# A change to a kernel

A Trainium2 kernel in Tile for eight cores. Each change is traced through the code before it is run; then its result is given, and at the end why.

## The inputs

From the reference program:

~~~python
kernel_name = 'mk_perceiver_d1_seqx_r4_761e1c'
~~~

The reference program's inputs, by name, type and shape, before any split over the cores:

~~~text
x: bfloat16 [2, 256, 256]
ctx_1024: bfloat16 [2, 4096, 256]
L0_xattn_w_q: bfloat16 [256, 256]
L0_xattn_w_kv: bfloat16 [256, 32]
L0_xattn_w_concat: bfloat16 [256, 256]
L0_attn_W_qkv: bfloat16 [256, 3072]
L0_attn_b_qkv: bfloat16 [3072]
L0_attn_W_out: bfloat16 [1024, 256]
L0_attn_b_out: bfloat16 [256]
L0_ffn_gate_w: bfloat16 [16, 256]
L0_ffn_gate_bias: bfloat16 [16]
L0_ffn_Wg: bfloat16 [16, 128, 256]
L0_ffn_Wu: bfloat16 [16, 128, 256]
L0_ffn_Wd: bfloat16 [16, 256, 128]
L0_ffn_Ws_g: bfloat16 [256, 256]
L0_ffn_Ws_u: bfloat16 [256, 256]
L0_ffn_Ws_d: bfloat16 [256, 256]
~~~

## The kernel

This version passes the check below. Lines that stand in the diff are not repeated here, as marked.

~~~python
import concourse.bass as bass
import concourse.tile as tile
from concourse import mybir
from concourse.masks import make_identity
BF = mybir.dt.bfloat16
F32 = mybir.dt.float32
ACT = mybir.ActivationFunctionType
ALU = mybir.AluOpType
AX = mybir.AxisListType
ET = mybir.EngineType
ALL = [list(range(8))]
R8 = ("core_a", "core_b", "hbm")
R4 = ("core_b", "hbm")
def input_shard_spec():
    return {
        "x": ("core_a", R4, None),
        "ctx_1024": ("core_a", R4, None),
        "L0_ffn_Wg": (R8, None, None),
        "L0_ffn_Wu": (R8, None, None),
        "L0_ffn_Wd": (R8, None, None),
        "L0_ffn_Ws_g": (R8, None),
        "L0_ffn_Ws_u": (R8, None),
        "L0_ffn_Ws_d": (R8, None),
    }
VW = 17
WG, WU, WD, WSG, WSU, WSD, WTOT = 0, 512, 1024, 1536, 1600, 1664, 1728
def kernel(tc, ins, outs):
    nc = tc.nc
    V, S, G, T, SP = nc.vector, nc.scalar, nc.gpsimd, nc.tensor, nc.sync
    mm = T.matmul
    with (
        tc.sbuf_pool(name="c", bufs=1) as cp,
        tc.sbuf_pool(name="w", bufs=3) as wp,
        tc.psum_pool(name="ps", bufs=1) as pp,
        tc.manual_schedule(engines={ET.PE, ET.Activation, ET.DVE, ET.Pool, ET.SP}),
    ):
        def tl(shape, dt, name):
            return cp.tile(shape, dt, name=name)
        def bk(bank, name, dt=F32, n=1):
            return pp.tile([128, (512 if dt == F32 else 1024) * n], dt, offset=2048 * bank, name=name)
        x_in = tl([64, 256], BF, "x_in")
        ctx = tl([128, 8, 256], BF, "ctx")
        wq = tl([128, 2, 256], BF, "wq")
        wkv = tl([128, 2, 32], BF, "wkv")
        csrc = ins["ctx_1024"][0].rearrange("(p c) d -> p c d", c=8)
        SP.dma_start(out=x_in[:], in_=ins["x"][0])
        S.dma_start(out=ctx[:, 0:2, :], in_=csrc[:, 0:2, :])
        SP.dma_start(out=wkv[:], in_=ins["L0_xattn_w_kv"].rearrange("(c p) n -> p c n", p=128))
        S.dma_start(out=ctx[:, 2:4, :], in_=csrc[:, 2:4, :])
        SP.dma_start(out=wq[:], in_=ins["L0_xattn_w_q"].rearrange("(c p) n -> p c n", p=128))
        SP.dma_start(out=ctx[:, 4:8, :], in_=csrc[:, 4:8, :])
        wnat = tl([128, 3, 2, 256], BF, "wnat")
        wdn = tl([128, 2, 2, 128], BF, "wdn")
        wsn = tl([32, 3, 256], BF, "wsn")
        SP.dma_start(out=wnat[:, 0], in_=ins["L0_ffn_Wg"].rearrange("e i h -> i e h"))
        SP.dma_start(out=wnat[:, 1], in_=ins["L0_ffn_Wu"].rearrange("e i h -> i e h"))
        for e in range(2):
            SP.dma_start(out=wdn[:, e], in_=ins["L0_ffn_Wd"][e].rearrange("(c p) i -> p c i", p=128))
        for n, nm in enumerate(("g", "u", "d")):
            SP.dma_start(out=wsn[:, n], in_=ins["L0_ffn_Ws_" + nm][:, :])
        wqkv = tl([128, 2, 3072], BF, "wqkv")
        wqs = ins["L0_attn_W_qkv"].rearrange("(c p) n -> p c n", p=128)
        SP.dma_start(out=wqkv[:, :, 1024:2048], in_=wqs[:, :, 1024:2048])
        wc = tl([128, 2, 256], BF, "wc")
        for hf in range(2):
            SP.dma_start(out=wc[64 * hf:64 * hf + 64], in_=ins["L0_xattn_w_concat"][128 * hf:128 * hf + 128].rearrange("(t p) n -> p t n", t=2))
        wout = tl([128, 8, 256], BF, "wout")
        SP.dma_start(out=wout[:], in_=ins["L0_attn_W_out"].rearrange("(k p) n -> p k n", p=128))
        bq = tl([128, 8], BF, "bq")
        bv = tl([128, 8], BF, "bv")
        bo = tl([1, 256], BF, "bo")
        gw = tl([16, 256], BF, "gw")
        gb = tl([1, 16], BF, "gb")
        bqkv = ins["L0_attn_b_qkv"]
        with nc.allow_non_contiguous_dma(reason="small bias"):
            SP.dma_start(out=bq[:], in_=bqkv[0:1024].rearrange("(k p) -> p k", p=128))
            SP.dma_start(out=bv[:], in_=bqkv[2048:3072].rearrange("(k p) -> p k", p=128))
# ... lines 78 to 85 stand in the diff
        ident = tl([128, 128], BF, "ident")
        make_identity(nc, ident[:])
        G.memset(mhalf[:], -0.5)
        mask = tl([128, 4, 2], BF, "mask")
# ... lines 90 to 96 stand in the diff
        ones1 = tl([1, 64], BF, "ones1")
        G.memset(ones1[:], 1.0)
        vs = tl([128, 2, 16, 65], BF, "vs")
        G.memset(vs[:, :, :, 64:65], 1.0)
        idx = tl([64, 16], F32, "idx")
        G.iota(idx[:], pattern=[[1, 16]], base=0, channel_multiplier=0, allow_small_or_imprecise_dtypes=True)
        g8 = tl([64, 8], F32, "g8")
        G.memset(g8[:], -1e30)
        def pe_warm(dst, n):
            for _ in range(n):
                mm(dst, lhsT=zer[:, 0:128], rhs=zer[:, 0:dst.shape[-1]], start=True, stop=True, skip_group_check=True)
        wz = bk(4, "wz")
        pe_warm(wz[:, 0:512], 6)
        st = tl([64, 6], F32, "st")
        mv = tl([64, 2], F32, "mv")
        V.bn_stats(out=st[:], in_=x_in[:])
        V.bn_aggr(out=mv[:], in_=st[:])
        ve = tl([64, 1], F32, "ve")
        V.tensor_scalar(out=ve[:], in0=mv[:, 1:2], scalar1=1e-5, scalar2=None, op0=ALU.add)
        rs = tl([64, 1], F32, "rs")
        G.tensor_tensor(out=rs[:], in0=ve[:], in1=mhalf[0:64, 0:1], op=ALU.pow)
        xn = tl([64, 256], BF, "xn")
        V.tensor_scalar(out=xn[:], in0=x_in[:], scalar1=mv[:, 0:1], scalar2=rs[:], op0=ALU.subtract, op1=ALU.mult)
# ... lines 120 to 126 stand in the diff
                for c in range(2):
                    T.transpose(ps[:, (c * 2 + k) * 128:(c * 2 + k + 1) * 128], ctx[:, 2 * p + k, c * 128:(c + 1) * 128], ident[:])
            eng(ctxT[:, :, p * 256:(p + 1) * 256], ps[:, 0:512].rearrange("p (c k) -> p c k", c=2))
        def ctx_K(p, eng, bank):
# ... lines 131 to 137 stand in the diff
                for c in range(2):
                    mm(vps_[0][:, ch * 16:(ch + 1) * 16], lhsT=ctxT[:, c, ch * 128:(ch + 1) * 128], rhs=wkv[:, c, 16:32], start=(ch == 0 and c == 0), stop=(c == 1), skip_group_check=True)
        ctx_T(0, S.copy, 0)
        tps = bk(5, "tps1", BF)
        for c in range(2):
            T.transpose(tps[:, c * 64:(c + 1) * 64], xn[:, c * 128:(c + 1) * 128], ident[0:64, 0:64])
        xnT = tl([128, 2, 64], BF, "xnT")
        V.tensor_copy(xnT[:].rearrange("p c f -> p (c f)"), tps[:, 0:128])
        ctx_T(1, S.copy, 1)
        qps = bk(6, "qps")
        for hf in range(2):
            for c in range(2):
                mm(qps[:, hf * 64:(hf + 1) * 64], lhsT=wq[:, c, hf * 128:(hf + 1) * 128], rhs=xnT[:, c, :], start=(c == 0), stop=(c == 1))
        ctx_K(0, S.copy, 7)
        Qbd = tl([128, 2, 8, 64], BF, "Qbd")
        for hf in range(2):
            V.tensor_tensor(
                out=Qbd[:, hf],
# ... lines 156 to 172 stand in the diff
            if i >= NIT:
                return
            sps[i] = bk(2 * (i % 2), f"sps{i}", F32, 2)
            for u, (c, hf) in enumerate(units[i]):
                mm(sps[i][:, u * 512:(u + 1) * 512], lhsT=kt(c), rhs=Qbd[:, hf].rearrange("p a b -> p (a b)"), start=True, stop=True)
        def do_exp(i):
            Pt[i] = wp.tile([128, 1024], BF, name=f"P{i}", tag="P", bufs=4)
            S.activation(Pt[i][:], sps[i][:], ACT.Exp, scale=0.25)
        def do_PV(i):
            for u, (c, hf) in enumerate(units[i]):
                for rb in range(4):
                    j = hf * 4 + rb
                    mm(
                        ops_[0][:, j * VW:(j + 1) * VW], lhsT=Pt[i][:, (u * 4 + rb) * 128:(u * 4 + rb + 1) * 128], rhs=vt(c),
# ... lines 187 to 202 stand in the diff
        ops_[0] = bk(4, "ops")
        tb = [0]
        def pt(name, dt=BF):
            tb[0] ^= 1
            return bk(5 + tb[0], name, dt)
        bg = {}
        def at(i):
            def deco(f):
# ... lines 211 to 218 stand in the diff
                cc.wait_inc(cc.sems[0], n, acquire=[dst])
# ... lines 220 to 252 stand in the diff
            ps = pt(f"wps{m}")
            for e in range(2):
                for c in range(2):
# ... lines 256 to 266 stand in the diff
                for c in range(2):
                    k = n * 2 + c
                    T.transpose(ps[:, k * 32:(k + 1) * 32], wsn[:, n, c * 128:(c + 1) * 128], ident[0:32, 0:32])
            V.tensor_copy(wt[:, WSG:WSG + 192], ps[:, 0:192])
            gather(wall[:], wt[:], "w")
            for m, off in ((0, WSG), (1, WSU)):
# ... lines 273 to 287 stand in the diff
        wcc = tl([128, 2, 256], BF, "wcc")
        woutc = tl([128, 8, 256], BF, "woutc")
        boc = tl([1, 256], BF, "boc")
        wmean = tl([128, 10], F32, "wmean")
        bmean = tl([1, 1], F32, "bmean")
        @at(12)
        def _():
            V.tensor_scalar(out=xc[:], in0=x_in[:], scalar1=mv[:, 0:1], scalar2=None, op0=ALU.subtract)
            V.tensor_copy(xch[:], xc[:])
            V.tensor_tensor(out=xcl[:], in0=xc[:], in1=xch[:], op=ALU.subtract)
        @at(18)
        def _():
            V.reduce_sum(out=wmean[:, 0:2], in_=wc[:], axis=AX.X)
            V.tensor_scalar(out=wmean[:, 0:2], in0=wmean[:, 0:2], scalar1=1.0 / 256, scalar2=None, op0=ALU.mult)
            for t in range(2):
                V.tensor_scalar(out=wcc[:, t], in0=wc[:, t], scalar1=wmean[:, t:t + 1], scalar2=None, op0=ALU.subtract)
        def wo_mean(k4):
            V.reduce_sum(out=wmean[:, 2 + k4 * 4:6 + k4 * 4], in_=wout[:, 4 * k4:4 * k4 + 4], axis=AX.X)
            V.tensor_scalar(out=wmean[:, 2 + k4 * 4:6 + k4 * 4], in0=wmean[:, 2 + k4 * 4:6 + k4 * 4], scalar1=1.0 / 256, scalar2=None, op0=ALU.mult)
            for k in range(4 * k4, 4 * k4 + 4):
                V.tensor_scalar(out=woutc[:, k], in0=wout[:, k], scalar1=wmean[:, 2 + k:3 + k], scalar2=None, op0=ALU.subtract)
        at(19)(lambda: wo_mean(0))
        at(21)(lambda: wo_mean(1))
# ... lines 311 to 326 stand in the diff
            V.tensor_scalar(out=gwc[:], in0=gw[:], scalar1=gm1[:], scalar2=None, op0=ALU.subtract)
        @at(24)
        def _():
            acc[0] = bk(7, "acc")
            a = acc[0]
            for c in range(2):
                mm(a[:, c * 64:(c + 1) * 64], lhsT=xch[:, c * 128:(c + 1) * 128], rhs=ident[0:64, 0:64], start=(c == 0), stop=False, skip_group_check=True)
            for c in range(2):
                mm(a[:, c * 64:(c + 1) * 64], lhsT=xcl[:, c * 128:(c + 1) * 128], rhs=ident[0:64, 0:64], start=False, stop=False, skip_group_check=True)
            mm(a[0:64, 128:384], lhsT=ident[0:64, 0:64], rhs=x_in[:], start=False, stop=False, skip_group_check=True)
        def const_c(ks):
            for k in ks:
                for c in range(2):
                    mm(acc[0][:, c * 64:(c + 1) * 64], lhsT=woutc[:, k, c * 128:(c + 1) * 128], rhs=bv[:, k:k + 1].to_broadcast([128, 64]), start=False, stop=False, skip_group_check=True)
        def const_r(ks):
            for k in ks:
# ... lines 343 to 365 stand in the diff
            if i == 1:
                do_PV(0)
            if i >= 1:
                do_PV(i)
# ... lines 370 to 387 stand in the diff
        on = tl([128, 8, 16], BF, "on")
# ... lines 389 to 395 stand in the diff
            for t in range(2):
                mm(x1ps[:, c * 64:(c + 1) * 64], lhsT=wcc[:, t, c * 128:(c + 1) * 128], rhs=oT[:, t * 64:(t + 1) * 64], start=False, stop=(t == 1), skip_group_check=True)
        x1T = tl([128, 2, 64], BF, "x1T")
# ... lines 399 to 436 stand in the diff
                for j in range(4 * hf, 4 * hf + 4):
                    for hp in range(2):
                        mm(
                            gps[c][hp][:, j * 64:(j + 1) * 64],
                            lhsT=wkT[64 * hp:64 * hp + 64, j, c * 128:(c + 1) * 128],
                            rhs=QS[64 * hp:64 * hp + 64, j, :], start=True, stop=True, skip_group_check=True,
                        )
# ... lines 444 to 455 stand in the diff
                mm(vkp[:, kc_:kc_ + 1], lhsT=sqk[:, c, 2 * kc_:2 * kc_ + 2, :].rearrange("p r f -> p (r f)"), rhs=onesm[:, 0:1], start=(c == 0), stop=(c == 1), skip_group_check=True)
        vk = tl([128, 2], F32, "vk")
# ... lines 458 to 483 stand in the diff
                col = (jj % 4) * 65
                for par in range(2):
                    h = par * 8 + jj
                    pc = (h % 2) * 512 + (h // 2) * 64
                    for kc_ in range(2):
# ... lines 489 to 499 stand in the diff
                V.tensor_copy(o2T[:, 2 * aa:2 * aa + 2, :].rearrange("p a b -> p (a b)"), ps[:, 0:256])
            else:
                S.copy(o2T[:, 2 * aa:2 * aa + 2, :].rearrange("p a b -> p (a b)"), ps[:, 0:256])
        for aa in range(2):
            for J in range(2 * aa, 2 * aa + 2):
                for par in range(2):
                    for c in range(2):
# ... lines 507 to 533 stand in the diff
        V.scalar_tensor_tensor(out=sfc[:], in0=th[:], scalar=0.5, in1=gb5[:], op0=ALU.mult, op1=ALU.add)
        s4 = sfc[:].rearrange("p (g e) -> p g e", e=4)
        pr = tl([64, 4, 6], F32, "pr")
        V.tensor_tensor(out=pr[:, :, 0:2], in0=s4[:, :, 0:2], in1=s4[:, :, 2:4], op=ALU.add)
        V.tensor_tensor(out=pr[:, :, 2:5], in0=s4[:, :, 0:3], in1=s4[:, :, 1:4], op=ALU.add)
        V.tensor_tensor(out=pr[:, :, 5:6], in0=s4[:, :, 0:1], in1=s4[:, :, 3:4], op=ALU.add)
        sc = tl([64, 16], F32, "sc")
        V.tensor_scalar(out=sc[:], in0=th[:], scalar1=0.5, scalar2=0.5, op0=ALU.mult, op1=ALU.add)
        V.tensor_reduce(out=g8[:, 0:4], in_=pr[:], op=ALU.max, axis=AX.X)
        gm = tl([64, 8], F32, "gm")
        V.max(out=gm[:], in_=g8[:])
        pen = tl([64, 4], F32, "pen")
        V.tensor_scalar(out=pen[:], in0=g8[:, 0:4], scalar1=gm[:, 1:2], scalar2=-1e30, op0=ALU.is_lt, op1=ALU.mult)
        msk = tl([64, 16], F32, "msk")
        V.tensor_tensor(out=msk[:].rearrange("p (g e) -> p g e", e=4), in0=s4, in1=pen[:].rearrange("p (g o) -> p g o", o=1).to_broadcast([64, 4, 4]), op=ALU.add)
        em = tl([64, 8], F32, "em")
        V.max(out=em[:], in_=msk[:])
        cw = tl([64, 16], F32, "cw")
        sm = tl([64, 1], F32, "sm")
        V.scalar_tensor_tensor(out=cw[:], in0=msk[:], scalar=em[:, 3:4], in1=sc[:], op0=ALU.is_ge, op1=ALU.mult, accum_out=sm[:])
        V.tensor_scalar(out=sm[:], in0=sm[:], scalar1=1e-20, scalar2=None, op0=ALU.add)
        V.reciprocal(sm[:], sm[:])
        cwb = tl([64, 16], BF, "cwb")
        V.tensor_scalar(out=cwb[:], in0=cw[:], scalar1=sm[:], scalar2=2.5, op0=ALU.mult, op1=ALU.mult)
        sg = tl([128, 1152], BF, "sg")
# ... lines 559 to 565 stand in the diff
                    dst = (gq, uq)[m][e // 8][:, (e % 8) * 64:(e % 8 + 1) * 64]
                else:
                    dst = shp[:, m * 128 + (e - 16) * 64:m * 128 + (e - 15) * 64]
                for c in range(2):
                    o = off + (e % 2) * 256 + c * 128
                    lt = wall[:, e // 2, o:o + 128] if e < 16 else wsT[:, m, c, (e - 16) * 128:(e - 15) * 128]
                    mm(dst, lhsT=lt, rhs=x2T[:, c, :], start=(c == 0), stop=(c == 1))
        ORD = (0, 2, 1, 3)
        for q4 in ORD:
            for e in range(4 * q4, 4 * q4 + 4):
                proj(e)
            cs = slice(q4 * 256, (q4 + 1) * 256)
            ls = slice((q4 % 2) * 256, (q4 % 2 + 1) * 256)
            S.activation(sg[:, cs], gq[q4 // 2][:, ls], ACT.Silu)
            S.copy(uu[:, cs], uq[q4 // 2][:, ls])
        proj(16)
        proj(17)
# ... lines 583 to 594 stand in the diff
        r2p = tl([64, 1], F32, "r2p")
        G.tensor_scalar(out=r2p[:], in0=r2[:], scalar1=1.0, scalar2=None, op0=ALU.add)
        mr = tl([64, 1], F32, "mr")
# ... lines 598 to 604 stand in the diff
            if e < 16:
                rt = wall[:, e // 2, WD + (e % 2) * 256:WD + (e % 2) * 256 + 256]
            else:
                rt = wall[:, :, WSD + (e - 16) * 32:WSD + (e - 16) * 32 + 32]
            mm(yp[0:64, 0:256], lhsT=hh[:, e * 64:(e + 1) * 64], rhs=rt, start=(k == 0), stop=(k == 17))
            k += 1
        down(16)
        down(17)
        for q4 in ORD:
            cs = slice(q4 * 256, (q4 + 1) * 256)
            V.tensor_tensor(out=gu[:, cs], in0=sg[:, cs], in1=uu[:, cs], op=ALU.mult)
        for q4 in ORD:
            cs = slice(q4 * 256, (q4 + 1) * 256)
            V.tensor_tensor(out=hh[:, cs], in0=gu[:, cs], in1=cwp[q4 // 2][:, (q4 % 2) * 256:(q4 % 2 + 1) * 256], op=ALU.mult)
            for e in range(4 * q4, 4 * q4 + 4):
                down(e)
        x3 = tl([64, 256], BF, "x3")
        V.tensor_tensor(out=x3[:], in0=yp[0:64, 0:256], in1=x2s[:], op=ALU.add)
        fin = tl([64, 8, 256], BF, "fin")
        gather(fin[:], x3[:], "fin")
        SP.dma_start(out=outs[0].rearrange("b (r p) f -> p (b r) f", p=64), in_=fin[:])
~~~

## The check

Each version is built for the chip and then run in the instruction-level simulator with its race detector on. The run must end, and the outputs must be finite and agree with the reference within bounds. A version can fail by a data race, a semaphore race, a deadlock, NaN or inf, wrong values, a read of memory that it has not written, or a refusal by the build. The simulator fills memory that was never written with NaN and refuses most reads of bytes that still belong to an earlier tile. Tile gives a tile its slot at its first write; tiles of one tag take their slots in the order in which the code first writes them, while other ready work may be reordered; a deadlock over slots is found when the kernel is built. The race detector takes semaphore waits and drains, with what follows from them, as order. Queue order serves between TensorE's matmuls and transposes, except in the row-tile case below; on another engine it does not order a compute instruction's write after an earlier compute instruction's read, whatever the distance. It also counts as data races, when nothing orders them, two engines on one PSUM bank and 32-partition quadrant, reads included; two matmuls from different row tiles of one tiling mode into one bank and quadrant; and two Pool instructions in which different Q7 cores both read or both write the same 16 partitions, the cores being counted from each operand's start partition. A wait on an engine's compute instruction covers its earlier compute instructions. Most reads of SBUF or PSUM bytes last written under another tensor's name are refused, padding included.

## Change 1, to the kernel above

~~~diff
--- before.py
+++ after.py
@@ -78,8 +78,6 @@
         SP.dma_start(out=bo[:], in_=ins["L0_attn_b_out"].rearrange("(o n) -> o n", o=1))
         SP.dma_start(out=gw[:], in_=ins["L0_ffn_gate_w"][:, :])
         SP.dma_start(out=gb[:], in_=ins["L0_ffn_gate_bias"].rearrange("(o n) -> o n", o=1))
-        SP.dma_start(out=wqkv[:, :, 0:1024], in_=wqs[:, :, 0:1024])
-        SP.dma_start(out=wqkv[:, :, 2048:3072], in_=wqs[:, :, 2048:3072])
         zer = tl([128, 512], BF, "zer")
         V.memset(zer[:], 0.0)
         mhalf = tl([128, 64], F32, "mhalf")
@@ -90,7 +88,11 @@
         G.memset(mask[:], 1.0)
         G.affine_select(out=mask[:], in_=mask[:], compare_op=ALU.is_ge, fill=0.0, base=0, pattern=[[-16, 4], [-64, 2]], channel_multiplier=1)
         G.affine_select(out=mask[:], in_=mask[:], compare_op=ALU.is_ge, fill=0.0, base=15, pattern=[[16, 4], [64, 2]], channel_multiplier=-1)
-        pv = tl([128, 8, VW], BF, "pv")
+        pay = tl([128, 1024 + 8 * VW], BF, "pay")
+        PA = 512 + 8 * VW
+        def kcol(ch):
+            return ch * 128 if ch < 4 else PA + (ch - 4) * 128
+        pv = pay[:, 512:PA].rearrange("p (c v) -> p c v", v=VW)
         G.memset(pv[:, :, 16:17], 1.0)
         onesm = tl([128, 128], BF, "onesm")
         G.memset(onesm[:], 1.0 / 256)
@@ -120,7 +122,6 @@
         wk8 = tl([128, 2, 8, 16], BF, "wk8")
         V.tensor_copy(wk8[:], wkv[:, :, 0:16].rearrange("p c (o d) -> p c o d", o=1).to_broadcast([128, 2, 8, 16]))
         ctxT = tl([128, 2, 1024], BF, "ctxT")
-        K8 = tl([128, 1024], BF, "K8")
         def ctx_T(p, eng, bank):
             ps = bk(bank, f"cps{p}", BF)
             for k in range(2):
@@ -131,7 +132,7 @@
             ps = bk(bank, f"kps{p}")
             for c in range(2):
                 mm(ps[:, 0:256], lhsT=wk8[:, c].rearrange("p a b -> p (a b)"), rhs=ctxT[:, c, p * 256:(p + 1) * 256], start=(c == 0), stop=(c == 1))
-            eng(K8[:, p * 256:(p + 1) * 256], ps[:, 0:256])
+            eng(pay[:, kcol(2 * p):kcol(2 * p) + 256], ps[:, 0:256])
         vps_ = [None]
         def ctx_V(p):
             for ch in (2 * p, 2 * p + 1):
@@ -156,17 +157,17 @@
                 in0=qps[:, hf * 64:(hf + 1) * 64].rearrange("p (o q) -> p o q", o=1).to_broadcast([128, 8, 64]),
                 in1=mask[:].rearrange("p a (b o) -> p (a b) o", o=1).to_broadcast([128, 8, 64]), op=ALU.mult,
             )
-        K8o = tl([128, 3, 1024], BF, "K8o")
-        pvo = tl([128, 3, 8 * VW], BF, "pvo")
+        ko = [tl([128, PA], BF, f"koa{j}") for j in range(3)], [tl([128, 512], BF, f"kob{j}") for j in range(3)]
+        order = [(0, c) for c in range(8)] + [(j, c) for j in (1, 2, 3) for c in range(4)] + [(j, c) for j in (1, 2, 3) for c in range(4, 8)]
         ops_ = [None]
         first = [True]
         NIT = 32
         def kt(i):
-            s, ch = divmod(i, 8)
-            return (K8[:] if s == 0 else K8o[:, s - 1])[:, ch * 128:(ch + 1) * 128]
+            s_, ch = order[i]
+            return pay[:, kcol(ch):kcol(ch) + 128] if s_ == 0 else ko[ch // 4][s_ - 1][:, (ch % 4) * 128:(ch % 4 + 1) * 128]
         def vt(i):
-            s, ch = divmod(i, 8)
-            return pv[:, ch, :] if s == 0 else pvo[:, s - 1, ch * VW:(ch + 1) * VW]
+            s_, ch = order[i]
+            return pv[:, ch, :] if s_ == 0 else ko[0][s_ - 1][:, 512 + ch * VW:512 + (ch + 1) * VW]
         sps, Pt = {}, {}
         units = [[(0, 0), (1, 0)], [(0, 1), (1, 1)]] + [[(c, 0), (c, 1)] for c in range(2, NIT)]
         def do_S(i):
@@ -187,16 +188,16 @@
                         start=first[0], stop=(i == NIT - 1), skip_group_check=True,
                     )
                     first[0] = False
+        ctx_K(1, S.copy, 5)
         do_S(0)
         ctx_T(2, V.tensor_copy, 2)
         ctx_T(3, V.tensor_copy, 3)
-        ctx_K(1, S.copy, 5)
-        do_S(1)
         vps_[0] = bk(4, "vps_")
         ctx_V(0)
         ctx_V(1)
         ctx_K(2, V.tensor_copy, 6)
         ctx_K(3, V.tensor_copy, 7)
+        do_S(1)
         ctx_V(2)
         ctx_V(3)
         V.tensor_copy(pv[:, :, 0:16], vps_[0][:, 0:128].rearrange("p (k v) -> p k v", v=16))
@@ -211,8 +212,8 @@
                 bg.setdefault(i, []).append(f)
                 return f
             return deco
-        every_k = tl([16, 8, 1024], BF, "every_k")
-        every_v = tl([128, 8, 8 * VW], BF, "every_v")
+        every_a = tl([128, 8, PA], BF, "every_a")
+        every_b = tl([128, 8, 512], BF, "every_b")
         def gather(dst, src, nm):
             with tc.collective(replica_groups=ALL, shared_outs=[dst], sems=1) as cc:
                 n = cc.remote_dma_broadcast_einops(dst, src, remote_sem=cc.sems[0], repeat="R p f -> S p R f")
@@ -220,33 +221,22 @@
         slots = {}
         @at(0)
         def _():
-            gather(every_k[:], K8[0:16, :], "k")
-            gather(every_v[:], pv[:].rearrange("p a b -> p (a b)"), "v")
+            gather(every_a[:], pay[:, 0:PA], "ka")
+            gather(every_b[:], pay[:, PA:], "kb")
+            G.dma_start(out=wqkv[:, :, 0:1024], in_=wqs[:, :, 0:1024])
+            G.dma_start(out=wqkv[:, :, 2048:3072], in_=wqs[:, :, 2048:3072])
         @at(1)
         def _():
             pid = V.partition_id()
             for j in range(3):
                 slots[j] = V.snap((pid // 4) * 4 + (pid + (j + 1)) % 4)
             slots["b"] = V.snap((pid // 4) * 4)
-        rep = tl([16, 8, 16], BF, "rep")
-        kc = tl([16, 3, 1024], BF, "kc")
-        @at(2)
-        def _():
-            V.tensor_copy(rep[:], ident[0:16, 0:16].rearrange("p (o d) -> p o d", o=1).to_broadcast([16, 8, 16]))
-        def rep_slot(j, half):
-            if half == 0:
-                V.tensor_copy(kc[:, j:j + 1, :], every_k[:, bass.ds(slots[j], 1), :])
-            ps = pt(f"rep{j}{half}", F32)
-            mm(ps[:], lhsT=rep[:].rearrange("p a b -> p (a b)"), rhs=kc[:, j, half * 512:(half + 1) * 512], start=True, stop=True)
-            V.tensor_copy(K8o[:, j, half * 512:(half + 1) * 512], ps[:])
-            if half == 0:
-                V.tensor_copy(pvo[:, j:j + 1, :], every_v[:, bass.ds(slots[j], 1), :])
-        at(4)(lambda: rep_slot(0, 0))
-        at(5)(lambda: rep_slot(0, 1))
-        at(8)(lambda: rep_slot(1, 0))
-        at(9)(lambda: rep_slot(1, 1))
-        at(16)(lambda: rep_slot(2, 0))
-        at(17)(lambda: rep_slot(2, 1))
+        def take(j, b):
+            ev = every_b if b else every_a
+            V.tensor_copy(ko[b][j][:].rearrange("p (o f) -> p o f", o=1), ev[:, bass.ds(slots[j], 1), :])
+        for j in range(3):
+            at(4)(lambda j=j: take(j, 0))
+            at(10)(lambda j=j: take(j, 1))
         wt = tl([128, WTOT], BF, "wt")
         wall = tl([128, 8, WTOT], BF, "wall")
         def wtr(m, off):
@@ -256,11 +246,11 @@
                     k = e * 2 + c
                     T.transpose(ps[:, k * 128:(k + 1) * 128], wnat[:, m, e, c * 128:(c + 1) * 128] if m < 2 else wdn[:, e, c, :], ident[:])
             V.tensor_copy(wt[:, off:off + 512], ps[:, 0:512])
-        at(6)(lambda: wtr(0, WG))
-        at(7)(lambda: wtr(1, WU))
-        at(10)(lambda: wtr(2, WD))
+        at(3)(lambda: wtr(0, WG))
+        at(5)(lambda: wtr(1, WU))
+        at(7)(lambda: wtr(2, WD))
         wsT = tl([128, 2, 2, 256], BF, "wsT")
-        @at(11)
+        @at(9)
         def _():
             ps = pt("wps3")
             for n in range(3):
@@ -273,15 +263,13 @@
                 for c in range(2):
                     G.tensor_copy(wsT[:, m, c, :].rearrange("p (r f) -> p r f", r=8), wall[:, :, off + c * 32:off + c * 32 + 32])
         wkT = tl([128, 8, 256], BF, "wkT")
-        def wk_tr(J):
-            ps = pt(f"wk{J}")
+        def wk_tr(J, bank):
+            ps = bk(bank, f"wk{J}", BF)
             for jj in range(2):
                 j = J * 2 + jj
                 for c in range(2):
                     T.transpose(ps[:, (jj * 2 + c) * 128:(jj * 2 + c + 1) * 128], wqkv[:, c, 1024 + j * 128:1024 + (j + 1) * 128], ident[:])
-            V.tensor_copy(wkT[:, 2 * J:2 * J + 2, :].rearrange("p a b -> p (a b)"), ps[:, 0:512])
-        for J in range(4):
-            at(20 + J)(lambda J=J: wk_tr(J))
+            S.activation(wkT[:, 2 * J:2 * J + 2, :].rearrange("p a b -> p (a b)"), ps[:, 0:512], ACT.Copy, scale=0.125)
         xc = tl([64, 256], F32, "xc")
         xch = tl([64, 256], BF, "xch")
         xcl = tl([64, 256], BF, "xcl")
@@ -311,16 +299,14 @@
         acc = [None]
         gwT = tl([128, 2, 16], F32, "gwT")
         gb5 = tl([64, 16], F32, "gb5")
-        bqf = tl([128, 8], F32, "bqf")
         ident32 = tl([64, 64], F32, "ident32")
         gwc = tl([16, 256], F32, "gwc")
         gm1 = tl([16, 1], F32, "gm1")
-        @at(23)
+        @at(20)
         def _():
             V.reduce_sum(out=bmean[:], in_=bo[:], axis=AX.X)
             V.tensor_scalar(out=bmean[:], in0=bmean[:], scalar1=1.0 / 256, scalar2=None, op0=ALU.mult)
             V.tensor_scalar(out=boc[:], in0=bo[:], scalar1=bmean[:], scalar2=None, op0=ALU.subtract)
-            V.tensor_copy(bqf[:], bq[:])
             V.tensor_copy(ident32[:], ident[0:64, 0:64])
             V.reduce_sum(out=gm1[:], in_=gw[:], axis=AX.X)
             V.tensor_scalar(out=gm1[:], in0=gm1[:], scalar1=1.0 / 256, scalar2=None, op0=ALU.mult)
@@ -343,23 +329,28 @@
                 mm(acc[0][:, 128:384], lhsT=bv[:, k:k + 1].to_broadcast([128, 128]), rhs=wout[:, k, :], start=False, stop=False, skip_group_check=True)
         at(25)(lambda: const_c((0, 1, 2, 3)))
         at(26)(lambda: const_c((4, 5, 6, 7)))
-        at(27)(lambda: const_r((0, 1)))
-        at(28)(lambda: const_r((2, 3)))
-        at(29)(lambda: const_r((4, 5)))
-        at(30)(lambda: const_r((6, 7)))
-        @at(29)
-        def _():
-            a = acc[0]
-            for c in range(2):
-                mm(a[:, c * 64:(c + 1) * 64], lhsT=boc[:, c * 128:(c + 1) * 128], rhs=ones1[:], start=False, stop=False, skip_group_check=True)
-            mm(a[0:64, 128:384], lhsT=ones1[:], rhs=bo[:], start=False, stop=False, skip_group_check=True)
+        @at(22)
+        def _():
             ps = pt("gwp", F32)
             for c in range(2):
                 T.transpose(ps[:, c * 16:(c + 1) * 16], gwc[:, c * 128:(c + 1) * 128], ident32[0:16, 0:16])
             mm(ps[0:64, 32:48], lhsT=ones1[:], rhs=gb[:], start=True, stop=True, skip_group_check=True)
-            V.tensor_copy(gwT[:].rearrange("p a b -> p (a b)"), ps[:, 0:32])
+            V.tensor_scalar(out=gwT[:].rearrange("p a b -> p (a b)"), in0=ps[:, 0:32], scalar1=0.5, scalar2=None, op0=ALU.mult)
             V.scalar_tensor_tensor(out=gb5[:], in0=idx[:], scalar=-2.0 ** -22, in1=ps[0:64, 32:48], op0=ALU.mult, op1=ALU.add)
             V.tensor_scalar(out=gb5[:], in0=gb5[:], scalar1=0.5, scalar2=None, op0=ALU.add)
+        x1ps_ = [None]
+        @at(28)
+        def _():
+            x1ps_[0] = bk(5, "x1ps")
+            for c in range(2):
+                mm(x1ps_[0][:, c * 64:(c + 1) * 64], lhsT=xch[:, c * 128:(c + 1) * 128], rhs=ident[0:64, 0:64], start=(c == 0), stop=False, skip_group_check=True)
+            a = acc[0]
+            for c in range(2):
+                mm(a[:, c * 64:(c + 1) * 64], lhsT=boc[:, c * 128:(c + 1) * 128], rhs=ones1[:], start=False, stop=False, skip_group_check=True)
+        epsr = tl([1, 64], F32, "epsr")
+        one_f = tl([1, 64], F32, "one_f")
+        G.memset(epsr[:], 256e-5)
+        G.memset(one_f[:], 1.0)
         for i in range(NIT):
             do_exp(i)
             do_S(i + 2)
@@ -370,18 +361,9 @@
             for f in bg.get(i, ()):
                 f()
         a = acc[0]
-        def warm(dst, n, w=256):
-            for _ in range(n):
-                mm(dst[:, 0:w], lhsT=zer[:, 0:128], rhs=zer[:, 0:w], start=True, stop=True, skip_group_check=True)
-        x1ps = bk(5, "x1ps")
-        for c in range(2):
-            mm(x1ps[:, c * 64:(c + 1) * 64], lhsT=xch[:, c * 128:(c + 1) * 128], rhs=ident[0:64, 0:64], start=(c == 0), stop=False, skip_group_check=True)
-        g00 = bk(0, "g00")
-        g01 = bk(1, "g01")
-        g10 = bk(2, "g10")
-        g11 = bk(3, "g11")
-        gps = [[g00, g01], [g10, g11]]
-        warm(g00, 6)
+        x1ps = x1ps_[0]
+        for J in range(2):
+            wk_tr(J, J)
         o3 = ops_[0][:, 0:8 * VW].rearrange("p (j v) -> p j v", v=VW)
         rden = tl([128, 8, 1], F32, "rden")
         V.reciprocal(rden[:], o3[:, :, 16:17])
@@ -389,7 +371,7 @@
         V.tensor_tensor(out=on[:], in0=o3[:, :, 0:16], in1=rden[:].to_broadcast([128, 8, 16]), op=ALU.mult)
         ps = bk(6, "otp", BF)
         T.transpose(ps[:, 0:128], on[:].rearrange("p a b -> p (a b)"), ident[:])
-        warm(g00, 3)
+        wk_tr(2, 2)
         oT = tl([128, 128], BF, "oT")
         V.tensor_copy(oT[:], ps[:, 0:128])
         for c in range(2):
@@ -399,38 +381,44 @@
         V.tensor_copy(x1T[:].rearrange("p a b -> p (a b)"), x1ps[:, 0:128])
         ev2 = tl([128, 8, 128], BF, "ev2")
         gather(ev2[:], x1T[:].rearrange("p a b -> p (a b)"), "x1")
+        wk_tr(3, 3)
+        vps = bk(6, "vps")
+        mm(vps[0:64, 0:64], lhsT=one_f[:], rhs=epsr[:], start=True, stop=False)
         for c in range(2):
-            for t in range(2):
-                mm(a[:, c * 64:(c + 1) * 64], lhsT=wcc[:, t, c * 128:(c + 1) * 128], rhs=oT[:, t * 64:(t + 1) * 64], start=False, stop=False, skip_group_check=True)
-        for t in range(2):
-            mm(a[0:64, 128:384], lhsT=oT[:, t * 64:(t + 1) * 64], rhs=wc[:, t, :], start=False, stop=False, skip_group_check=True)
-        vps = bk(6, "vps")
-        for c in range(2):
-            mm(vps[0:64, 0:64], lhsT=x1T[:, c, :], rhs=x1T[:, c, :], start=(c == 0), stop=(c == 1))
+            mm(vps[0:64, 0:64], lhsT=x1T[:, c, :], rhs=x1T[:, c, :], start=False, stop=(c == 1))
         veb = tl([64, 1], F32, "veb")
         gsc = tl([64, 64], F32, "gsc")
         V.scalar_tensor_tensor(out=gsc[:], in0=vps[0:64, 0:64], scalar=1.0 / 256, in1=ident32[:], op0=ALU.mult, op1=ALU.mult, accum_out=veb[:])
-        V.tensor_scalar(out=veb[:], in0=veb[:], scalar1=1e-5, scalar2=None, op0=ALU.add)
         rq = tl([64, 1], F32, "rq")
         G.tensor_tensor(out=rq[:], in0=veb[:], in1=mhalf[0:64, 0:1], op=ALU.pow)
         q2 = bk(4, "q2")
         for j in range(8):
             for c in range(2):
                 mm(q2[:, j * 64:(j + 1) * 64], lhsT=wqkv[:, c, j * 128:(j + 1) * 128], rhs=x1T[:, c, :], start=(c == 0), stop=(c == 1))
-        warm(g00, 4)
+        q2s = tl([128, 512], F32, "q2s")
+        S.copy(q2s[:], q2[:])
+        for c in range(2):
+            for t in range(2):
+                mm(a[:, c * 64:(c + 1) * 64], lhsT=wcc[:, t, c * 128:(c + 1) * 128], rhs=oT[:, t * 64:(t + 1) * 64], start=False, stop=False, skip_group_check=True)
+        const_r((0, 1))
         rBp = bk(5, "rBp")
         mm(rBp[:, 0:64], lhsT=rq[:].to_broadcast([64, 128]), rhs=ident32[:], start=True, stop=True)
-        rB = tl([128, 64], F32, "rB")
-        S.copy(rB[:], rBp[:, 0:64])
-        warm(g00, 6)
+        const_r((2, 3, 4, 5, 6, 7))
         QS = tl([128, 8, 64], BF, "QS")
         QR = tl([128, 8, 64], BF, "QR")
         for hf in range(2):
             sl = slice(4 * hf, 4 * hf + 4)
-            V.tensor_tensor(out=QR[:, sl], in0=q2[:, hf * 256:(hf + 1) * 256].rearrange("p (j q) -> p j q", j=4), in1=rB[:].rearrange("p (o q) -> p o q", o=1).to_broadcast([128, 4, 64]), op=ALU.mult)
+            V.tensor_tensor(out=QR[:, sl], in0=q2s[:, hf * 256:(hf + 1) * 256].rearrange("p (j q) -> p j q", j=4), in1=rBp[:, 0:64].rearrange("p (o q) -> p o q", o=1).to_broadcast([128, 4, 64]), op=ALU.mult)
         for hf in range(2):
             sl = slice(4 * hf, 4 * hf + 4)
-            V.tensor_tensor(out=QS[:, sl], in0=QR[:, sl], in1=bqf[:, sl].rearrange("p (j o) -> p j o", o=1).to_broadcast([128, 4, 64]), op=ALU.add)
+            V.tensor_tensor(out=QS[:, sl], in0=QR[:, sl], in1=bq[:, sl].rearrange("p (j o) -> p j o", o=1).to_broadcast([128, 4, 64]), op=ALU.add)
+        xT = tl([128, 2, 4, 64], BF, "xT")
+        V.tensor_copy(xT[:].rearrange("p c r f -> p r c f"), ev2[:, bass.ds(slots["b"], 4), :].rearrange("p r (c f) -> p r c f", c=2))
+        def xk(c, kc_):
+            return xT[:, c, 2 * kc_:2 * kc_ + 2, :].rearrange("p r f -> p (r f)")
+        sqk = tl([128, 2, 4, 64], BF, "sqk")
+        V.tensor_tensor(out=sqk[:], in0=xT[:], in1=xT[:], op=ALU.mult)
+        gps = [[bk(0, "g00"), bk(1, "g01")], [bk(2, "g10"), bk(3, "g11")]]
         Gs = tl([128, 2, 1024], BF, "Gs")
         for hf in range(2):
             for c in range(2):
@@ -444,12 +432,9 @@
         for c in range(2):
             S.copy(Gs[:, c, 0:512], gps[c][0][:])
             V.tensor_copy(Gs[:, c, 512:1024], gps[c][1][:])
-        xT = tl([128, 2, 4, 64], BF, "xT")
-        V.tensor_copy(xT[:].rearrange("p c r f -> p r c f"), ev2[:, bass.ds(slots["b"], 4), :].rearrange("p r (c f) -> p r c f", c=2))
-        def xk(c, kc_):
-            return xT[:, c, 2 * kc_:2 * kc_ + 2, :].rearrange("p r f -> p (r f)")
-        sqk = tl([128, 2, 4, 64], BF, "sqk")
-        V.tensor_tensor(out=sqk[:], in0=xT[:], in1=xT[:], op=ALU.mult)
+        for t in range(2):
+            mm(a[0:64, 128:384], lhsT=oT[:, t * 64:(t + 1) * 64], rhs=wc[:, t, :], start=False, stop=False, skip_group_check=True)
+        mm(a[0:64, 128:384], lhsT=ones1[:], rhs=bo[:], start=False, stop=False, skip_group_check=True)
         vkp = bk(6, "vkp")
         for kc_ in range(2):
             for c in range(2):
@@ -458,26 +443,28 @@
         V.tensor_scalar(out=vk[:], in0=vkp[:, 0:2], scalar1=1e-5, scalar2=None, op0=ALU.add)
         rk = tl([128, 2], F32, "rk")
         G.tensor_tensor(out=rk[:], in0=vk[:], in1=mhalf[:, 0:2], op=ALU.pow)
-        rk8 = tl([128, 2], F32, "rk8")
-        G.tensor_scalar(out=rk8[:], in0=rk[:], scalar1=0.125, scalar2=None, op0=ALU.mult)
+        def v_mm(kc_, half, bank):
+            vp = bk(bank, f"v{kc_}{half}")
+            for c in range(2):
+                mm(vp[:], lhsT=xk(c, kc_), rhs=wqkv[:, c, 2048 + half * 512:2048 + (half + 1) * 512], start=(c == 0), stop=(c == 1))
+            V.tensor_scalar(out=vs[:, kc_, half * 8:(half + 1) * 8, 0:64], in0=vp[:].rearrange("p (h d) -> p h d", d=64), scalar1=rk[:, kc_:kc_ + 1], scalar2=None, op0=ALU.mult)
         Ps = tl([128, 2, 1024], BF, "Ps")
-        s2 = [bk(4, "s20", F32, 2), bk(0, "s21", F32, 2)]
+        v_mm(0, 0, 4)
+        v_mm(0, 1, 5)
         for kc_ in range(2):
-            for half in range(2):
-                for c in range(2):
-                    mm(s2[kc_][:, half * 512:(half + 1) * 512], lhsT=xk(c, kc_), rhs=Gs[:, c, half * 512:(half + 1) * 512], start=(c == 0), stop=(c == 1))
-            S.activation(Ps[:, kc_, :], s2[kc_][:], ACT.Exp, scale=rk8[:, kc_:kc_ + 1])
+            s2 = bk(2 * kc_, f"s2{kc_}", F32, 2)
+            for c in range(2):
+                for half in range(2):
+                    mm(s2[:, half * 512:(half + 1) * 512], lhsT=xk(c, kc_), rhs=Gs[:, c, half * 512:(half + 1) * 512], start=(c == 0), stop=(c == 1))
+            S.activation(Ps[:, kc_, :], s2[:], ACT.Exp, scale=rk[:, kc_:kc_ + 1])
+        v_mm(1, 0, 6)
+        v_mm(1, 1, 4)
         dsl = tl([1, 1], F32, "dsl")
         S.activation(dsl[:], g8[0:1, 0:1], ACT.Silu)
-        for kc_, half, bank in ((0, 0, 2), (0, 1, 3), (1, 0, 6), (1, 1, 2)):
-            vp = bk(bank, f"v{kc_}{half}")
-            for c in range(2):
-                mm(vp[:], lhsT=xk(c, kc_), rhs=wqkv[:, c, 2048 + half * 512:2048 + (half + 1) * 512], start=(c == 0), stop=(c == 1))
-            V.tensor_scalar(out=vs[:, kc_, half * 8:(half + 1) * 8, 0:64], in0=vp[:].rearrange("p (h d) -> p h d", d=64), scalar1=rk[:, kc_:kc_ + 1], scalar2=None, op0=ALU.mult)
         o2 = tl([128, 8, 64], BF, "o2")
         rd2 = tl([128, 2, 4, 1], F32, "rd2")
         o2T = tl([128, 4, 128], BF, "o2T")
-        opt = [bk(4, "op0"), bk(5, "op1")]
+        opt = [bk(0, "op0"), bk(1, "op1")]
         for aa in range(2):
             opv = opt[aa][:, 0:260].rearrange("p (j v) -> p j v", v=65)
             for jj in range(4 * aa, 4 * aa + 4):
@@ -489,11 +476,8 @@
                         mm(opt[aa][64 * par:64 * par + 64, col:col + 65], lhsT=Ps[:, kc_, pc:pc + 64], rhs=vs[:, kc_, h, :], start=(kc_ == 0), stop=(kc_ == 1))
             V.reciprocal(rd2[:, aa], opv[:, :, 64:65])
             V.tensor_tensor(out=o2[:, 4 * aa:4 * aa + 4, :], in0=opv[:, :, 0:64], in1=rd2[:, aa].to_broadcast([128, 4, 64]), op=ALU.mult)
-        gq = [bk(0, "gq0"), bk(1, "gq1")]
-        uq = [bk(4, "uq0"), bk(5, "uq1")]
         for aa in range(2):
-            warm(gq[0], 2)
-            ps = bk(3 if aa == 0 else 6, f"o2t{aa}", BF)
+            ps = bk(2 + aa, f"o2t{aa}", BF)
             for J in range(2 * aa, 2 * aa + 2):
                 T.transpose(ps[:, (J % 2) * 128:(J % 2 + 1) * 128], o2[:, 2 * J:2 * J + 2, :].rearrange("p a b -> p (a b)"), ident[:])
             if aa == 0:
@@ -507,27 +491,24 @@
                         mm(a[:, c * 64:(c + 1) * 64], lhsT=woutc[:, par * 4 + J, c * 128:(c + 1) * 128], rhs=o2T[:, J, par * 64:(par + 1) * 64], start=False, stop=(J == 3 and par == 1), skip_group_check=True)
         x2f = tl([128, 2, 64], F32, "x2f")
         V.tensor_copy(x2f[:].rearrange("p a b -> p (a b)"), a[:, 0:128])
-        sq2 = tl([128, 2, 64], BF, "sq2")
-        S.activation(sq2[:], x2f[:], ACT.Square)
-        warm(gq[0], 2)
-        var = bk(2, "var")
-        lg = bk(3, "lg")
+        lg = bk(2, "lg")
+        var = bk(6, "var")
+        mm(var[0:64, 0:64], lhsT=one_f[:], rhs=epsr[:], start=True, stop=False)
+        for c in range(2):
+            mm(var[0:64, 0:64], lhsT=x2f[:, c, :], rhs=x2f[:, c, :], start=False, stop=(c == 1))
         for c in range(2):
             mm(lg[0:64, 0:16], lhsT=x2f[:, c, :], rhs=gwT[:, c, :], start=(c == 0), stop=(c == 1))
-        for c in range(2):
-            mm(var[0:64, 0:1], lhsT=sq2[:, c, :], rhs=onesm[:, 0:1], start=(c == 0), stop=(c == 1))
         ve2 = tl([64, 1], F32, "ve2")
-        V.tensor_scalar(out=ve2[:], in0=var[0:64, 0:1], scalar1=1e-5, scalar2=None, op0=ALU.add)
+        V.scalar_tensor_tensor(out=gsc[:], in0=var[0:64, 0:64], scalar=1.0 / 256, in1=ident32[:], op0=ALU.mult, op1=ALU.mult, accum_out=ve2[:])
         r2 = tl([64, 1], F32, "r2")
         G.tensor_tensor(out=r2[:], in0=ve2[:], in1=mhalf[0:64, 0:1], op=ALU.pow)
-        r2h = tl([64, 1], F32, "r2h")
-        G.tensor_scalar(out=r2h[:], in0=r2[:], scalar1=0.5, scalar2=None, op0=ALU.mult)
         th = tl([64, 16], F32, "th")
-        S.activation(th[:], lg[0:64, 0:16], ACT.Tanh, scale=r2h[:])
-        warm(gq[0], 6)
-        r2B = bk(6, "r2B")
+        S.activation(th[:], lg[0:64, 0:16], ACT.Tanh, scale=r2[:])
+        for J in range(4):
+            for par in range(2):
+                mm(a[0:64, 128:384], lhsT=o2T[:, J, par * 64:(par + 1) * 64], rhs=wout[:, par * 4 + J, :], start=False, stop=(J == 3 and par == 1), skip_group_check=True)
+        r2B = bk(3, "r2B")
         mm(r2B[:, 0:64], lhsT=r2[:].to_broadcast([64, 128]), rhs=ident32[:], start=True, stop=True)
-        warm(gq[0], 3)
         x2T = tl([128, 2, 64], BF, "x2T")
         V.tensor_tensor(out=x2T[:], in0=x2f[:], in1=r2B[:, 0:64].rearrange("p (o q) -> p o q", o=1).to_broadcast([128, 2, 64]), op=ALU.mult)
         sfc = tl([64, 16], F32, "sfc")
@@ -559,7 +540,9 @@
         uu = tl([128, 1152], BF, "uu")
         gu = tl([128, 1024], BF, "gu")
         hh = tl([128, 1152], BF, "hh")
-        shp = bk(2, "shp")
+        shp = bk(6, "shp")
+        gq = [bk(0, "gq0"), bk(1, "gq1")]
+        uq = [bk(4, "uq0"), bk(5, "uq1")]
         def proj(e):
             for m, off in ((0, WG), (1, WU)):
                 if e < 16:
@@ -583,12 +566,9 @@
         S.activation(sg[:, 1024:1152], shp[:, 0:128], ACT.Silu)
         S.copy(uu[:, 1024:1152], shp[:, 128:256])
         G.tensor_tensor(out=hh[:, 1024:1152], in0=sg[:, 1024:1152], in1=uu[:, 1024:1152], op=ALU.mult)
-        cwp = [bk(3, "cwp0"), bk(6, "cwp1")]
+        cwp = [bk(2, "cwp0"), bk(3, "cwp1")]
         for e in range(16):
             mm(cwp[e // 8][:, (e % 8) * 64:(e % 8 + 1) * 64], lhsT=cwb[:, e:e + 1].to_broadcast([64, 128]), rhs=ident[0:64, 0:64], start=True, stop=True)
-        for J in range(4):
-            for par in range(2):
-                mm(a[0:64, 128:384], lhsT=o2T[:, J, par * 64:(par + 1) * 64], rhs=wout[:, par * 4 + J, :], start=False, stop=(J == 3 and par == 1), skip_group_check=True)
         x2 = tl([64, 256], F32, "x2")
         xsum = tl([64, 1], F32, "xsum")
         S.activation(x2[:], a[0:64, 128:384], ACT.Copy, accum_out=xsum[:])
@@ -598,7 +578,7 @@
         G.tensor_scalar(out=mr[:], in0=xsum[:], scalar1=-1.0 / 256, scalar2=r2[:], op0=ALU.mult, op1=ALU.mult)
         x2s = tl([64, 256], F32, "x2s")
         G.tensor_scalar(out=x2s[:], in0=x2[:], scalar1=r2p[:], scalar2=mr[:], op0=ALU.mult, op1=ALU.add)
-        yp = bk(2, "yp")
+        yp = bk(6, "yp")
         k = 0
         def down(e):
             nonlocal k
~~~

### Trace

1. Hunks in order.
- 78: two `wqkv` loads leave SP.
- 90: `pv` becomes a view of `pay` [128,1160]; `PA` and `kcol` are new.
- 120/131: `K8` goes; `ctx_K` writes `pay`.
- 156: `ko` tiles and `order` replace `K8o`, `pvo`.
- 187: `ctx_K(1)` moves before `do_S(0)`, `do_S(1)` moves later.
- 211/220: `every_a`, `every_b`, two gathers, the `wqkv` loads on Pool, `take`.
- 256/273: weight transposes move; `wk_tr` gets banks and 0.125.
- 311/343: `bqf` goes; the 23 block moves to 20, `gwp` to 22, `x1ps` to 28; `epsr`, `one_f` are new.
- 370 to 459: the tail is reordered over banks 0 to 7; `warm` goes.
- 459 to 598: `v_mm`, `s2`, `opt`, `o2t`, `lg`, `var`, `shp`, `gq`, `uq`, `cwp`, `yp` change banks or order.

2. Layout of `pay`. `PA = 512 + 8 * VW` = 512+136 = 648. `kcol` gives 0 and 256 for p=0,1, then 648 and 904 for p=2,3, whose last column is 1159; the width is 1160. `pv` is columns 512 to 647, 8 rows of 17. No range overlaps another. Column 16 of each row comes from `G.memset(pv[:, :, 16:17], 1.0)`, columns 0 to 15 from the copy of `vps_`. All bytes of both gathers' sources are written.

3. Gathers. `gather(every_a[:], pay[:, 0:PA], "ka")` sends [128,648] into [128,8,648]; the second sends [128,512] into [128,8,512]. Both match `R p f -> S p R f`. Does anything overwrite `pay` while peers read it? No later line writes `pay`, so the send is safe. The receive side keeps `cc.wait_inc(cc.sems[0], n, acquire=[dst])`.

4. Chunk order. `order` has 8+12+12 = 32 entries, equal to `NIT`. Index 0 is (0,0); 8 is (1,0); 19 is (3,3); 20 is (1,4); 31 is (3,7). `kt(8)` reads `koa0[:, 0:128]`; `kt(20)` reads `kob0[:, 0:128]`; `kt(31)` reads `kob2[:, 384:512]`. `vt(31)` reads `koa2[:, 631:648]`, the end of the tile. `do_S(8)` is issued in trip 6, after `take(j, 0)` in trip 4; `do_S(20)` in trip 18, after `take(j, 1)` in trip 10. `slots` is set in trip 1. `lambda j=j` binds each j. K and V share the order, so the softmax sums are over the same set.

5. Could `take` deadlock? VectorE stops in trip 4 until all cores have sent. The sends depend on `ctx_K`, `vps_` and the memset, all before the loop. Meanwhile PE works on local chunks, and no send needs a VectorE instruction after `take`. No cycle.

6. Prologue banks. `do_S(0)` uses banks 0,1 after `cps0`, `cps1`; `kps1` takes bank 5 after `tps1`, `kps2` bank 6 after `qps`, `kps3` bank 7 after `kps0`. `cps2`, `cps3` hold banks 2,3 and are read by VectorE before `do_S(1)` writes there. Chunks 0 and 1, which `do_S(1)` needs, exist since `ctx_K(0)`.

7. Loop banks. `pt` toggles from 0: `wps0` 6, `wps1` 5, `wps2` 6, `wps3` 5, `gwp` 6. `x1ps` at 28 takes bank 5, last held by `wps3`, whose copy was in trip 9; no `pt` follows. `gwc` and `ident32` are made in trip 20, read in 22; `boc` from 20 is read in 28, `xch` from 12 too.

8. `wqkv` on Pool: plain, equal dtype, 128 partitions outermost, 2 KiB runs, which the Trainium skill allows on the software queue. The first readers are `q2` and `v_mm`, far later under the same name; the key columns 1024:2048 stay on SP. Tile supplies the waits.

9. Tail, banks 0 to 3. `wk0` to `wk3` are written after the last `exp` of `sps` and read by ScalarE; `g00` to `g11` then take those banks. In the `gps` loop row tiles 0 and 64 (`hp`) write different banks. Gs copies put ScalarE on `gps[c][0]` and VectorE on `gps[c][1]`, different banks. `s2` for kc 0 takes 0,1 and for kc 1 takes 2,3; each half is one bank, so the interleaved c and half groups do not clear each other's bits.

10. Tail, banks 4 to 6. Bank 4: `ops`, `q2` (read into `q2s`), `v00`, `v11`, `uq0`. Bank 5: `x1ps`, `rBp`, `v01`, `uq1`. Bank 6: `otp`, `vps`, `vkp`, `v10`, `var`, `shp`, `yp`. Each owner's last read stands in the code before the next owner's first write: for instance `vk` reads `vkp` before `v_mm(1, 0, 6)`, `uu[:, 1024:1152]` reads `shp` before `yp`. Later banks: `op0`, `op1` in 0,1, then `gq`; `o2t0`, `lg`, `cwp0` in 2; `o2t1`, `r2B`, `cwp1` in 3. `lg` is read by Tanh and `r2B` by `x2T` before `cwp`. No owner is used again.

11. Accumulator in bank 7. Only the first matmul of trip 24 has start. Columns 128:384 get `x_in` on 64 partitions, then `const_r` on 128. Upper partitions have clear bits in quadrants 2 and 3, since the start matmul wrote 128 partitions, and are overwritten; they are never read. All terms return: `boc` with `ones1` in trip 28, `wcc`, `const_r` over (0,1) and (2..7), `wc`, `bo` with `ones1`, and `o2T` after `x2f`. The VectorE read `x2f` of `a[:, 0:128]` comes before the PE writes to columns 128:384 of the same bank: is that a collision? Tile serializes two engines on one bank within a tensor, so it closes. `x2` reads after the `stop`.

12. Variance. `one_f` and `epsr` add 256e-5 to every element, and the scale 1/256 leaves 1e-5 on the diagonal picked by `ident32`. Both are [1,64] Pool memsets placed before the loop. K=1 and K=128 both begin at row 0, so no two row tiles of one mode meet. `var` uses the fp32 `x2f`, which loses no precision against the old bf16 squares. The reused `gsc` is scratch that VectorE rewrites with Tile's order.

13. Scales. The 0.125 of `rk8` moves into `wkT`, and `rk` alone scales Exp. The 0.5 of `r2h` moves into `gwT`, read only by `lg`. Both are powers of two. `bq` in bf16 replaces its own fp32 copy.

14. Operands. `QR` has in0 `q2s` in SBUF and in1 `rBp` in PSUM, one PSUM tensor input, the limit the Trainium skill gives. `gsc` pairs PSUM with SBUF. No Pool instruction touches PSUM. All two-input VectorE operands begin at partition 0.

15. Stale names: `warm`, `bqf`, `K8`, `rB`, `rk8`, `r2h`, `sq2` have no remaining use in the printed lines. Space: the old K/V buffers, about 33 KiB, give way to about 30 KiB with `q2s`, so the total shrinks.

16. VectorE order in the tail: `xT` now waits for the x1 gather before the Gs copies. That gather needs only `x1T`, written earlier on every core; `QS` precedes `xT`. No cycle.

17. Weighing: no fault survives. The riskiest new access is the reuse of bank 7 by `o2T` matmuls after the `x2f` read, closed by Tile's same-bank order within `acc`; next is the remote read of `pay`, closed by there being no later write. The forecast is a pass.

Verdict before the run: it passes the check (chance of passing: 86 in 100).

### Result

The version passed the check.

## Why change 1 passed

A near version read memory that it had not written, or went out of bounds:

~~~text
concourse.bass_interp.WorkerFailure: Worker process crashed during simulation: 2 (exit code 1), 3 (exit code 1), 4 (exit code 1), 5 (exit code 1), 6 (exit code 1), 8 (exit code 1)
Worker 2 raised RuntimeError: Attempt to read data for sbuf tensor kob0_219 (id: 43) accessed memory that's uninitialized
(The other workers' errors are in this exception's `raised`, and on stderr.)
~~~

From that version to this one (the hunks that bear on the fault; one other is left out):

~~~diff
--- before.py
+++ after.py
@@ -90,6 +90,8 @@
         G.affine_select(out=mask[:], in_=mask[:], compare_op=ALU.is_ge, fill=0.0, base=15, pattern=[[16, 4], [64, 2]], channel_multiplier=-1)
         pay = tl([128, 1024 + 8 * VW], BF, "pay")
-        K8 = pay[:, 0:1024]
-        pv = pay[:, 1024:].rearrange("p (c v) -> p c v", v=VW)
+        PA = 512 + 8 * VW
+        def kcol(ch):
+            return ch * 128 if ch < 4 else PA + (ch - 4) * 128
+        pv = pay[:, 512:PA].rearrange("p (c v) -> p c v", v=VW)
         G.memset(pv[:, :, 16:17], 1.0)
         onesm = tl([128, 128], BF, "onesm")
@@ -156,5 +158,5 @@
                 in1=mask[:].rearrange("p a (b o) -> p (a b) o", o=1).to_broadcast([128, 8, 64]), op=ALU.mult,
             )
-        ko = [tl([128, 512], BF, f"koa{j}") for j in range(3)], [tl([128, 512 + 8 * VW], BF, f"kob{j}") for j in range(3)]
+        ko = [tl([128, PA], BF, f"koa{j}") for j in range(3)], [tl([128, 512], BF, f"kob{j}") for j in range(3)]
         order = [(0, c) for c in range(8)] + [(j, c) for j in (1, 2, 3) for c in range(4)] + [(j, c) for j in (1, 2, 3) for c in range(4, 8)]
         ops_ = [None]
@@ -163,8 +165,8 @@
         def kt(i):
             s_, ch = order[i]
-            return K8[:, ch * 128:(ch + 1) * 128] if s_ == 0 else ko[ch // 4][s_ - 1][:, (ch % 4) * 128:(ch % 4 + 1) * 128]
+            return pay[:, kcol(ch):kcol(ch) + 128] if s_ == 0 else ko[ch // 4][s_ - 1][:, (ch % 4) * 128:(ch % 4 + 1) * 128]
         def vt(i):
             s_, ch = order[i]
-            return pv[:, ch, :] if s_ == 0 else ko[1][s_ - 1][:, 512 + ch * VW:512 + (ch + 1) * VW]
+            return pv[:, ch, :] if s_ == 0 else ko[0][s_ - 1][:, 512 + ch * VW:512 + (ch + 1) * VW]
         sps, Pt = {}, {}
         units = [[(0, 0), (1, 0)], [(0, 1), (1, 1)]] + [[(c, 0), (c, 1)] for c in range(2, NIT)]
@@ -211,6 +213,6 @@
                 return f
             return deco
-        every_a = tl([128, 8, 512], BF, "every_a")
-        every_b = tl([128, 8, 512 + 8 * VW], BF, "every_b")
+        every_a = tl([128, 8, PA], BF, "every_a")
+        every_b = tl([128, 8, 512], BF, "every_b")
         def gather(dst, src, nm):
             with tc.collective(replica_groups=ALL, shared_outs=[dst], sems=1) as cc:
@@ -220,6 +222,6 @@
         @at(0)
         def _():
-            gather(every_a[:], pay[:, 0:512], "ka")
-            gather(every_b[:], pay[:, 512:], "kb")
+            gather(every_a[:], pay[:, 0:PA], "ka")
+            gather(every_b[:], pay[:, PA:], "kb")
             G.dma_start(out=wqkv[:, :, 0:1024], in_=wqs[:, :, 0:1024])
             G.dma_start(out=wqkv[:, :, 2048:3072], in_=wqs[:, :, 2048:3072])
~~~

The easiest place to break is the time at which a remote chunk's V columns become local. `order` puts (1,0) at index 8, so trip 8's `do_PV(8)` uses `vt(8)`. The trip's `bg` functions run after its `do_PV`, so a copy must be in an earlier trip.

Here `vt` returns `ko[0][s_ - 1][:, 512 + ch * VW:512 + (ch + 1) * VW]`, that is `koa0[:, 512:529]`. `koa0` is [128, 648] and is filled by `take(0, 0)` in trip 4, from `every_a`, which carries `pay[:, 0:PA]`: K of chunks 0 to 3 and all V. `kob` holds only K of chunks 4 to 7, first needed at index 20 by `do_S(20)` in trip 18, after `take(j, 1)` in trip 10.

In the near version V lay behind `kob`'s 512 K columns, and `vt` read `ko[1]`. With `take(j, 1)` in trip 10, `do_PV(8)` in trip 8 reads `kob0` columns never written. The message names `kob0_219` as uninitialized and names no instruction; in the code `do_PV(8)` is the first reader of `kob0`, two trips before the copy that fills it. A read written before its producer gets no wait on it. The rule is the check's: a matmul's read of unwritten memory, as here, fails. On a chip the near version would consume stale SBUF bytes (not run).

The trace in hindsight. The forecast was right. Step 4 decided it: it placed V in `koa2[:, 631:648]` and `take(j, 0)` in trip 4. It dated only `do_S(8)` and `do_S(20)`, never `do_PV(8)` in trip 8, the read that failed in the near version; step 17 instead ranked bank 7 as the riskiest. Step 5 is false in "no send needs a VectorE instruction after `take`": the "w" gather sends `wt`, which VectorE copies fill in trips 3, 5, 7 and 9, three of them after trip 4, and the x1 gather sends `x1T`, a VectorE copy. What holds is that the "ka" and "kb" sends need none. Step 3's "while peers read it" and step 17's "remote read of `pay`" are false as well: a broadcast with `repeat=` is a push, so each core sends its own `pay` and no peer reads it. What holds is that no later line rewrites `pay` under the core's own send. The pass settles, for the simulator, the doubts on bank 7, the send's read of `pay` and deadlock.

To carry over. When gathered data is split into pieces copied in at different loop trips, check every consumer's first trip, V as well as K, against the trip of the copy that fills its own tile, counting that background work runs after the trip's matmuls.
